# A change to a kernel

A Trainium2 kernel in raw Bass. Each change is traced through the code before it is run; then its result is given, and at the end why.

## The kernel

This version passes the check below. Parts that the changes do not touch are left out, as marked.

~~~python
from contextlib import ExitStack
import concourse.bass as bass
from concourse import mybir
F32, BF16 = mybir.dt.float32, mybir.dt.bfloat16
U32 = mybir.dt.uint32
ALU, ACT, AX = mybir.AluOpType, mybir.ActivationFunctionType, mybir.AxisListType
P = 128
EPS = 1e-5
# ... lines 9 to 22 stand in the diff
    SEQS = 4
    S = 2
    ROUNDS = B // (SEQS * S)
    N = SEQS * T
    KC, CH = 96, C // 96
    DI = A["out_w"].shape[1]
    MB = DI // P
    L = 3
# ... lines 31 to 37 left out
    SIDE = 2
    E, HD = 3, 64
    H, DH, HG = 12, 16, 4
    HGS = H // HG
# ... lines 42 to 52 stand in the diff
        primed = []
        def sem(name, prime=True):
            s = ctx.enter_context(nc.semaphore(name))
            if prime:
                primed.append(s)
            return s
# ... lines 59 to 121 left out
        k2, qc = ([part(1, s, 3)[:, m, :] for s in range(S)] for m in range(2))
        vv, mixed = ([arena[s][:, 2, x * SEQS * C:(x + 1) * SEQS * C].rearrange("p (b c) -> p b c", b=SEQS)
# ... lines 124 to 136 stand in the diff
        stored = sem("stored", False)
        bc_stored = [sem(f"bc_stored{s}", False) for s in range(S)]
        bc_loaded = [sem(f"bc_loaded{x}", False) for x in range(ROWS_B)]
        consts = sem("consts", False)
        consts_dve = sem("consts_dve", False)
        log_a_capped = sem("log_a_capped", False)
        log_a = sem("log_a", False)
        set_up = sem("set_up", False)
        rows_ready = sem("rows_ready", False)
        rows_picked = sem("rows_picked", False)
# ... lines 147 to 154 stand in the diff
        u_ready, gate_in, gate_ready = each("u_ready"), each("gate_in"), each("gate_ready")
        abs_ready, soft_ready, delta_ready, w_ready = each("abs_ready"), each("soft_ready"), each("delta_ready"), each("w_ready")
        y_ready = each("y_ready")
        top_in, top_out, qc_ready, max_ready = each("top_in"), each("top_out"), each("qc_ready"), each("max_ready")
# ... lines 159 to 165 left out
        dve_link = sem("dve_link")
        act_link = sem("act_link")
        weights = [
            (in_w[:, 0:2], A["in_w"].rearrange("l (k p) n -> p l k n", p=KC)),
            (in_w[:, 2], A["in_w2"].rearrange("(k p) n -> p k n", p=KC)),
            (norm_w[:], A["norm_w"].rearrange("l (k p) -> p l k", p=KC)),
            (conv_w[:, 0:2], A["conv_w"].rearrange("l (m p) o k -> p l m (o k)", p=P)),
            (conv_w[:, 2], A["conv_w2"].rearrange("(m p) o k -> p m (o k)", p=P)),
# ... lines 174 to 221 left out
        LOADED = 16 * (len(weights) + len(padded))
        ctx.enter_context(nc.allow_non_contiguous_dma(reason="small vectors, loaded once"))
# ... lines 224 to 257 stand in the diff
                    x, k = place[name]
                    wait_free(x, k + 1)
                def turn(name, src):
                    for k in range(CH):
                        tile, filled = fill(name + (k,))
# ... lines 263 to 279 left out
                def scan(s, l):
                    yield
                    yield
                    for n in range(NS):
# ... lines 284 to 289 stand in the diff
                                            start=n == 0, stop=n == NS - 1)
                        ins.then_inc(summed, 1)
                        yield
                def post(s, l):
                    yield
                    pe.wait_ge(y_ready[s], nth(i, L, l + 1))
                    for p in range(2):
                        tile, filled = fill(("out", s, l, p))
                        for b in range(2 * p, 2 * p + 2):
                            for m in range(MB):
                                ins = pe.matmul(tile[:, (b % 2) * C:(b % 2 + 1) * C], y[s][:, m, b * T:(b + 1) * T],
# ... lines 301 to 326 stand in the diff
                    yield
                    emptied(("x", s, l))
                    for m in range(MB):
                        tile, filled = fill(("dt", s, l, m))
                        pe.matmul(tile[:, :], dt_w[:, l, m * P:(m + 1) * P], x_dbl[s][0:R, :],
                                  start=True, stop=True).then_inc(filled, 1)
                        if m == 1:
                            yield
                    yield
                    yield
                    yield
                def turn_probs(name, score, s, t):
                    emptied(score)
                    tile, filled = fill(name)
                    for b in range(SEQS):
                        ins = pe.transpose(tile[:, b * P:(b + 1) * P], probs[s][t % 2][:, b, :], ident[:, :])
                    ins.then_inc(filled, 1)
                def weighted_values(name, turned_probs, s, t, first, width):
                    emptied(turned_probs)
                    tile, filled = fill(name)
                    for b in range(SEQS):
# ... lines 348 to 353 stand in the diff
                    yield
                    emptied(("gate", s, 0))
                    tile, filled = fill(("gate", s, 1))
# ... lines 357 to 365 left out
                            yield
# ... lines 367 to 373 stand in the diff
                        for b in range(SEQS):
                            at = slice(b * T, (b + 1) * T)
                            ins = pe.matmul(tile[:, at], q_[:, at], k_[:, at], start=False, stop=True, skip_group_check=True)
                        ins.then_inc(filled, 1)
# ... lines 378 to 392 stand in the diff
                    for k in range(CH):
                        emptied(("yT", s, k))
                    to_tokens(("proj", s), s, ep_w, ep_b)
                def heads(s):
# ... lines 397 to 404 left out
                    to_tokens(("v1", s), s, v_w, v_b)
# ... lines 406 to 427 stand in the diff
                    for k in range(CH):
                        emptied(("yT1", s, k))
                    to_tokens(("proj1", s), s, o_w, o_b)
                def mlp(s):
                    yield from norm(s, L + 2)
                    yield
                    turned(s, L + 2)
                    for m in range(FB):
                        from_xT(("hid", s, m), s, lambda k: ffn_wi[:, k, m * P:(m + 1) * P], P)
                        if m % 2:
                            yield
                    pe.wait_ge(hid_ready[s], nth(i, 1, 1))
                    for p in range(2):
                        tile, filled = fill(("ffn", s, p))
                        for b in range(2 * p, 2 * p + 2):
                            for m in range(FB):
                                ins = pe.matmul(tile[:, (b % 2) * C:(b % 2 + 1) * C], hid[s][:, m, b * T:(b + 1) * T],
# ... lines 445 to 452 stand in the diff
                sp.sem_inc(x, 1)
            sp.sem_inc(stored, 16)
            sp.dma_start(ids, A["ids"]).then_inc(ids_loaded, 16)
            for to, src in weights:
                sp.dma_start(to, src).then_inc(loaded, 16)
# ... lines 458 to 464 stand in the diff
                        if n == 0:
                            sp.wait_ge(bc_stored[s], i * (16 * L) + 16 * (l + 1))
                            sp.sem_inc(gate_sp, 1)
                        sp.wait_ge(weighed, nth(i, SCANS * NS, max(Q - ROWS_B + 1, 0)))
                        sp.sem_inc(gate_sp, 1)
                        sp.dma_start(bc[Q % ROWS_B][:, :, :], scratch[s:s + 1, :, n, :].broadcast_to([P, 2, N])
                                     ).then_inc(bc_loaded[Q % ROWS_B], 16)
                        yield
# ... lines 473 to 490 stand in the diff
                    yield
                def mlp(s):
                    for slot in range(6):
                        yield
                    for p in range(2):
                        x, k = place[("ffn", s, p)]
# ... lines 497 to 506 stand in the diff
            pool.memset(identb[:, :], 0.0)
# ... lines 508 to 518 left out
            def gather(s):
                for b in range(SEQS):
                    pool.indirect_dma_start(out=h[s][:, b, :], out_offset=None, in_=A["emb"][:, :],
                                            in_offset=bass.IndirectOffsetOnAxis(ap=rows_now[:, s, b:b + 1], axis=0)
                                            ).then_inc(gathered[s], 16)
            pool.wait_ge(rows_ready, 1)
            pool.tensor_copy(rows_now[:, :, :], rows[:, 0:S * SEQS].rearrange("p (s b) -> p s b", s=S)).then_inc(rows_picked, 1)
# ... lines 526 to 532 stand in the diff
                        if n == 0:
                            pool.wait_ge(w_ready[s], nth(i, L, l + 1))
                        pool.wait_ge(bc_loaded[Q % ROWS_B], i * (16 * SCANS * NS // ROWS_B) + 16 * (Q // ROWS_B + 1))
                        pool.wait_ge(summed, nth(i, SCANS * NS, max(Q - BUFS + 1, 0)))
                        pool.tensor_tensor(state[Q % BUFS][:, :, :], w[s][:, :, :],
                                           bc[Q % ROWS_B][:, 0:1, :].broadcast_to([P, MB, N]), ALU.mult).then_inc(input_ready, 1)
                        yield
# ... lines 540 to 554 stand in the diff
                def heads(s):
                    yield from norm(s, L + 1)
                def mlp(s):
                    yield from norm(s, L + 2)
                    for slot in range(4):
                        yield
                    for p in range(2):
                        x, k = place[("ffn", s, p)]
                        pool.wait_ge(free[x], nth(i, per_bank[x], k + 1))
                    pool.tensor_copy(rows_now[:, s, :], rows[:, bass.ds((i + 1) * (SEQS * S) + s * SEQS, SEQS)]
                                     ).then_inc(rows_picked, 1)
# ... lines 566 to 572 stand in the diff
        def _(act):
            act.wait_ge(loaded, LOADED)
            act.wait_ge(log_a_capped, 1)
# ... lines 576 to 587 stand in the diff
                    return bank[x], free[x]
                def emptied(name):
                    x, k = place[name]
                    act.wait_ge(free[x], nth(i, per_bank[x], k + 1))
                def copy(name, to, parts=P, func=ACT.Copy, **how):
                    tile, freed = take(name)
                    act.activation(to, tile[0:parts, :], func, **how).then_inc(freed, 1)
# ... lines 595 to 599 left out
                def scan(s, l):
                    for n in range(NS):
                        if n == 0:
                            act.wait_ge(delta_ready[s], nth(i, L, l + 1))
                        for d in range(MB):
                            X = chunk(s, l, n) * MB + d
                            act.wait_ge(scanned, nth(i, SCANS * NS * MB, max(X - DECAYS + 1, 0)))
                            act.activation(dA[X % DECAYS][:, :].rearrange("p (b t) -> p b t", t=T)[:, :, 1:T],
                                           delta[s][:, d, :].rearrange("p (b t) -> p b t", t=T)[:, :, 1:T],
                                           ACT.Exp, scale=decay[:, l, d, n:n + 1]).then_inc(exp_ready, 1)
                        yield
# ... lines 611 to 629 stand in the diff
                        emptied(("in", s, l, m))
# ... lines 631 to 643 left out
                    for m in range(1, MB):
                        emptied(("dt", s, l, m))
                    link(act.activation(soft_e[s][:, :, :], soft_e[s][:, :, :], ACT.Exp, scale=-1.0))
# ... lines 647 to 664 stand in the diff
                    act.wait_ge(top_in[s], nth(i, 2, 1))
                    act.activation(small[:, s, 1], small[:, s, 1], ACT.Exp).then_inc(top_out[s], 1)
                    yield
                    for m, (to, parts) in enumerate(((q01, P), (k01, P), (q2, HD), (k2, HD))):
                        copy(("qk", s, m), to[s][0:parts, :], parts, ACT.Identity, bias=qk_b[0:parts, m:m + 1])
                        if m == 1:
                            act.wait_ge(top_in[s], nth(i, 2, 2))
                            act.activation(small[:, s, 3], small[:, s, 3], ACT.Exp).then_inc(top_out[s], 1)
                        if m % 2:
# ... lines 674 to 687 stand in the diff
                def heads(s):
                    yield from norm(s, L + 1)
                    yield
                    for x in range(2 * HGS):
                        g = x % HGS
                        to, bias = ((qT, q_b), (kT, k_b))[x // HGS]
                        copy(("q", s, x), to[s][:, g, :], P, ACT.Identity, bias=bias[:, g:g + 1])
                        if x % 2:
# ... lines 696 to 709 stand in the diff
                def mlp(s):
                    yield from norm(s, L + 2)
                    yield
                    for m in range(FB):
                        copy(("hid", s, m), hid[s][:, m, :], P, ACT.Identity, bias=ffn_bi[:, m:m + 1])
                        if m == FB - 1:
                            for x in range(FB - 2, FB):
                                emptied(("hid", s, x))
                            act.activation(hid[s][:, :, :], hid[s][:, :, :], ACT.Gelu).then_inc(hid_ready[s], 1)
                            act.preload_act_table_set(EXP_SET)
# ... lines 720 to 727 stand in the diff
            dve.memset(k_w[:, :, :, :], 0.0)
# ... lines 729 to 742 left out
            for l in range(2):
                for k in range(CH):
                    dve.tensor_scalar(in_w[:, l, k, :], in_w[:, l, k, :], norm_w[:, l, k:k + 1], None, ALU.mult)
# ... lines 746 to 757 stand in the diff
                    return bank[x], free[x]
                def emptied(name):
                    x, k = place[name]
                    dve.wait_ge(free[x], nth(i, per_bank[x], k + 1))
# ... lines 762 to 766 left out
                def scan(s, l):
# ... lines 768 to 771 left out
                    for n in range(NS):
                        Q = chunk(s, l, n)
# ... lines 774 to 785 left out
                def post(s, l):
                    dve.wait_ge(summed, nth(i, SCANS * NS, chunk(s, l, NS)))
                    dve.wait_ge(gate_ready[s], nth(i, L, l + 1))
                    for d in range(MB):
                        dve.scalar_tensor_tensor(out=y[s][:, d, :], in0=u[s][:, d, :], scalar=skip[:, l, d:d + 1],
                                                 in1=y_sum[d][:, :], op0=ALU.mult, op1=ALU.add).then_inc(y_free, 1)
# ... lines 792 to 804 stand in the diff
                    dve.sem_inc(gate_dve, 1)
# ... lines 806 to 808 left out
                    if stage < 2:
                        link(dve.tensor_tensor(mean_sq[:, s, :], mean_var[:, s, :, 0], mean_var[:, s, :, 0], ALU.mult))
                        dve.scalar_tensor_tensor(out=var[:, s, :], in0=mean_sq[:, s, :], scalar=EPS, in1=mean_var[:, s, :, 1],
                                                 op0=ALU.add, op1=ALU.add).then_inc(var_ready[s], 1)
# ... lines 813 to 819 stand in the diff
                        else:
                            ins = dve.tensor_scalar(xn[s][:, b, :], h[s][:, b, :], mean_var[:, s, b, 0:1], rstd[:, s, b:b + 1],
# ... lines 822 to 828 stand in the diff
                        acc = conv[s][:, m, :].rearrange("p (b t) -> p b t", t=T)
                        link(dve.tensor_scalar(acc, x, conv_w[:, l, m, 3:4], conv_b[:, l, m:m + 1], ALU.mult, ALU.add))
                        for lag in range(1, 4):
# ... lines 832 to 834 left out
                            if lag < 3:
# ... lines 836 to 844 stand in the diff
                                                  in1=soft_l[s][:, :, :], op0=ALU.mult, op1=ALU.max))
                    dve.tensor_tensor(delta[s][:, :, :], soft_l[s][:, :, :], soft_r[s][:, :, :], ALU.add).then_inc(delta_ready[s], 1)
# ... lines 847 to 855 stand in the diff
                    def spread(x):
                        return x.unsqueeze(2).broadcast_to([P, SEQS, E])
                    yield
                    tile, freed = take(("gate", s, 1))
# ... lines 860 to 891 left out
                    link(dve.scalar_tensor_tensor(out=acc[:, :, 1:T], in0=x[:, :, 0:T - 1], scalar=ec_w[:, 0:1],
                                                  in1=acc[:, :, 1:T], op0=ALU.mult, op1=ALU.add))
# ... lines 894 to 913 stand in the diff
                    for p in range(2):
                        emptied(("proj", s, p))
# ... lines 916 to 935 stand in the diff
                    for p in range(2):
                        emptied(("proj1", s, p))
                    yield from norm(s, L + 2)
                    for slot in range(4):
                        yield
                    dve.wait_ge(stored, i * (16 * S) + (16 * s + 16))
                    for p in range(2):
                        tile, freed = take(("ffn", s, p))
# ... lines 944 to 951 stand in the diff
    "dt_b": "L0_tok_dt_proj_b", "A_log": "L0_tok_A_log", "D": "L0_tok_D", "out_w": "L0_tok_out_proj_w",
# ... lines 953 to 979 left out
~~~

## The check

Each version is built for the chip and then run in the instruction-level simulator with its race detector on. The run must end, and the outputs must be finite and agree with the reference within bounds. A version can fail by a data race, a semaphore race, a deadlock, NaN or inf, wrong values, a read of memory that it has not written, or a refusal by the build. The simulator fills memory that was never written with NaN and refuses most reads of bytes that still belong to an earlier tile. The race detector takes semaphore waits and drains, with what follows from them, as order. Queue order serves between TensorE's matmuls and transposes, except in the row-tile case below; on another engine it does not order a compute instruction's write after an earlier compute instruction's read, whatever the distance. It also counts as data races, when nothing orders them, two engines on one PSUM bank and 32-partition quadrant, reads included; two matmuls from different row tiles of one tiling mode into one bank and quadrant; and two Pool instructions in which different Q7 cores both read or both write the same 16 partitions, the cores being counted from each operand's start partition. A wait on an engine's compute instruction covers its earlier compute instructions. Most reads of SBUF or PSUM bytes last written under another tensor's name are refused, padding included.

## Change 1, to the kernel above

~~~diff
--- before.py
+++ after.py
@@ -9,14 +9,19 @@
 MASKED = -3.0e38
 LARGEST_LOG = 80.0
 EXP_SET = "natural_log_exp_and_others"
-DVE_LINKS = 188
-ACT_LINKS = 6
+DVE_LINKS = (14, 188)
+ACT_LINKS = (1, 6)
 def nth(i, per, k):
     return i * per + (k + 1)
 def side_by_side(*tasks):
     tasks = list(tasks)
     while tasks:
         tasks = [task for task in tasks if next(task, "ended") != "ended"]
+def lasting(slots, task):
+    for slot in range(slots):
+        next(task, None)
+        yield
+    assert next(task, "ended") == "ended"
 def tower(nc, A, out, scratch):
     B, T = 128, 128
     V, C = A["emb"].shape
@@ -42,11 +47,16 @@
     HID = A["ffn_wi"].shape[1]
     FB = HID // P
     STAGES = L + 3
+    UNITS = 4
     GATHER = 16 * SEQS
-    TILES = S * (STAGES * CH + L * (2 * MB + 1 + MB + 2) + (2 + 4 + 2 + 3 * E + CH + 2)
-                 + (2 * HGS + 2 + 3 * H + CH + 2) + (FB + 2))
-    place = {}
-    per_bank = [len(range(x, TILES, SIDE)) for x in range(SIDE)]
+    BANKS = SIDE + MB
+    FIRST = CH + 3 * MB + 1
+    SCORES = (S - 1) * E + S * H
+    SIDES = S * (STAGES * CH + L * (2 * MB + 1 + MB + 2) + (2 + 4 + 2 + 3 * E + CH + 2)
+                 + (2 * HGS + 2 + 3 * H + CH + 2) + (FB + 2)) - SCORES
+    per_bank = [len(range(x, SIDES, SIDE)) for x in range(SIDE)] + [SCORES // MB] * MB
+    assert SCORES % MB == 0 and FIRST % SIDE == 0
+    places = {"first": {}, "loop": {}}
     with ExitStack() as ctx:
         def sb(name, shape, dt=F32):
             return ctx.enter_context(nc.sbuf_tensor(name, shape, dt))
@@ -124,13 +134,13 @@
                       for s in range(S)] for x in range(2))
         probs, probsT = ([[part(a, s, 3)[:, x, :].rearrange("p (b k) -> p b k", k=P) for x in range(2)]
                           for s in range(S)] for a in (3, 4))
-        neg_max, row_max, den, rden, coef = (sb(name, [P, S, 2, SEQS])
+        neg_max, row_max, den, rden, coef = (sb(name, [P, S, UNITS, SEQS])
                                              for name in ("neg_max", "row_max", "den", "rden", "coef"))
         qT, kT = ([part(a, s, HGS) for s in range(S)] for a in range(2))
         hid = [arena[s][:, 3:5, :].rearrange("p a (m n) -> p (a m) n", n=N) for s in range(S)]
         dA = [ctx.enter_context(nc.psum_tensor(f"dA{x}", [P, N], F32)) for x in range(DECAYS)]
         y_sum = [ctx.enter_context(nc.psum_tensor(f"y_sum{d}", [P, N], F32)) for d in range(MB)]
-        bank = [ctx.enter_context(nc.psum_tensor(f"side{x}", [P, 512], F32)) for x in range(SIDE)]
+        bank = [ctx.enter_context(nc.psum_tensor(f"side{x}", [P, 512], F32)) for x in range(SIDE)] + y_sum
         loaded = sem("loaded", False)
         ids_loaded = sem("ids_loaded", False)
         gathered = [sem(f"gathered{s}", False) for s in range(S)]
@@ -147,8 +157,8 @@
         gate_pool = sem("gate_pool", False)
         gate_dve = sem("gate_dve", False)
         gate_sp = sem("gate_sp", False)
-        full = [sem(f"full{x}") for x in range(SIDE)]
-        free = [sem(f"free{x}") for x in range(SIDE)]
+        full = [sem(f"full{x}") for x in range(BANKS)]
+        free = [sem(f"free{x}") for x in range(BANKS)]
         def each(name):
             return [sem(f"{name}{s}") for s in range(S)]
         var_ready, rstd_ready, xn_ready = each("var_ready"), each("rstd_ready"), each("xn_ready")
@@ -224,34 +234,50 @@
         block = ctx.enter_context(nc.Block())
         def chunk(s, l, n):
             return (l * S + s) * NS + n
-        def phases(scan, post, norm, before, experts, heads, mlp, scan_last=False):
+        def phases(part_, scan, post, norm, before, experts, heads, mlp, scan_last=False):
             def beside(*tasks):
                 side_by_side(*(reversed(tasks) if scan_last else tasks))
-            def onward(s, l):
+            def onward(s, l, ahead=0):
                 if l:
                     yield from post(s, l - 1)
-                yield from norm(s, l)
+                yield from norm(s, l, ahead)
                 yield
-                yield from (before(s, l) if l < L else experts(s))
-            side_by_side(onward(0, 0))
+                yield from (before(s, l, ahead) if l < L else experts(s))
+            def to_the_next():
+                yield from lasting(24, heads(0))
+                yield from lasting(7, mlp(0))
+                yield from lasting(13, onward(0, 0, ahead=1))
+            def to_the_end():
+                yield from lasting(18, onward(1, L))
+                yield from lasting(24, heads(1))
+                yield from lasting(7, mlp(1))
+            if part_ == "first":
+                side_by_side(onward(0, 0))
+                return
             for l in range(L):
                 beside(scan(0, l), onward(1, l))
                 beside(scan(1, l), onward(0, l + 1))
-            side_by_side(heads(0), onward(1, L))
-            side_by_side(heads(1), mlp(0))
-            side_by_side(mlp(1))
+            side_by_side(to_the_next(), to_the_end())
         @block.tensor
         def _(pe):
             pe.wait_ge(set_up, 1)
             pe.wait_ge(consts, 2)
-            with pe.Fori(0, ROUNDS) as i:
-                waited = [0] * SIDE
+            placed = {"side": 0, "scores": 0}
+            def program(part_, i):
+                place = places[part_]
+                waited = [0] * BANKS
                 def wait_free(x, tiles):
                     if tiles > waited[x] or not tiles:
                         pe.wait_ge(free[x], nth(i, per_bank[x], tiles))
                     waited[x] = max(tiles, waited[x])
                 def fill(name):
-                    x, k = place[name] = len(place) % SIDE, len(place) // SIDE
+                    x, k = place[name] = placed["side"] % SIDE, placed["side"] // SIDE
+                    placed["side"] += 1
+                    wait_free(x, k)
+                    return bank[x], full[x]
+                def fill_sum(name):
+                    x, k = place[name] = SIDE + placed["scores"] % MB, placed["scores"] // MB
+                    placed["scores"] += 1
                     wait_free(x, k)
                     return bank[x], full[x]
                 def emptied(name):
@@ -284,6 +310,8 @@
                         Q = chunk(s, l, n)
                         pe.wait_ge(weighed, nth(i, SCANS * NS, Q + 1))
                         for d in range(MB):
+                            if n == 0 and l == s == 0:
+                                wait_free(SIDE + d, 0)
                             if n == 0:
                                 pe.wait_ge(y_free, nth(i, SCANS * MB, (l * S + s - 1) * MB + d + 1 if l or s else 0))
                             ins = pe.matmul(y_sum[d][:, :], ident[:, :], state[Q % BUFS][:, d, :],
@@ -301,26 +329,26 @@
                                                 out_w[:, l, m, :], start=m == 0, stop=m == MB - 1)
                         ins.then_inc(filled, 1)
                     yield
-                def norm(s, stage):
-                    yield
-                    yield
-                    pe.wait_ge(xn_ready[s], nth(i, STAGES, stage + 1))
+                def norm(s, stage, ahead=0):
+                    yield
+                    yield
+                    pe.wait_ge(xn_ready[s], nth(i, STAGES, ahead * STAGES + stage + 1))
                     turn(("xT", s, stage), xn[s])
                 def turned(s, stage):
                     for k in range(CH):
                         emptied(("xT", s, stage, k))
-                def before(s, l):
+                def before(s, l, ahead=0):
                     turned(s, l)
                     def inner(m):
                         from_xT(("in", s, l, m), s, lambda k: in_w[:, l, k, m * P:(m + 1) * P], P)
-                    inner(0)
-                    inner(1)
-                    yield
-                    for m in range(2, 2 * MB):
-                        inner(m)
+                    for slot in range(MB + 1):
+                        if slot < MB:
+                            inner(slot)
+                        if slot:
+                            inner(MB + slot - 1)
                         yield
                     tile, filled = fill(("x", s, l))
-                    pe.wait_ge(u_ready[s], nth(i, L, l + 1))
+                    pe.wait_ge(u_ready[s], nth(i, L, ahead * L + l + 1))
                     for m in range(MB):
                         ins = pe.matmul(tile[0:XD, :], x_w[:, l, m, :], u[s][:, m, :], start=m == 0, stop=m == MB - 1)
                     ins.then_inc(filled, 1)
@@ -348,6 +376,19 @@
                         ins = pe.matmul(tile[:, b * width:(b + 1) * width], probsT[s][t % 2][:, b, :],
                                         vv[s][:, b, first:first + width], start=True, stop=True)
                     ins.then_inc(filled, 1)
+                def attend(s, count, tag, t0, width, lead, scores):
+                    for q in range(count + 2 + lead):
+                        if lead and q < count:
+                            scores(q)
+                        a = q - 1 - lead
+                        if 0 <= a < count:
+                            turn_probs(("pT" + tag, s, a), ("score" + tag, s, a), s, t0 + a)
+                        a = q - 2 - lead
+                        if 0 <= a < count:
+                            weighted_values(("av" + tag, s, a), ("pT" + tag, s, a), s, t0 + a, a * width, width)
+                        if not lead and q < count:
+                            scores(q)
+                        yield
                 def experts(s):
                     turned(s, L)
                     from_xT(("gate", s, 0), s, lambda k: gate1_w[:, k, :], 32)
@@ -367,7 +408,7 @@
                     to_tokens(("v", s), s, ev_w, ev_b)
                     yield
                     def expert_scores(e):
-                        tile, filled = fill(("score", s, e))
+                        tile, filled = (fill_sum if s else fill)(("score", s, e))
                         pe.matmul(tile[:, :], identb[:, :], causal[:, :, :].rearrange("p b k -> p (b k)"),
                                   start=True, stop=False, skip_group_check=True)
                         q_, k_ = ((qc[s][0:HD], k01[s][0:HD]), (q01[s][HD:P], k01[s][HD:P]), (q2[s][0:HD], k2[s][0:HD]))[e]
@@ -378,15 +419,7 @@
                     pe.wait_ge(qc_ready[s], nth(i, 1, 1))
                     for p in range(2):
                         emptied(("v", s, p))
-                    expert_scores(0)
-                    yield
-                    for e in range(E):
-                        if e + 1 < E:
-                            expert_scores(e + 1)
-                        turn_probs(("pT", s, e), ("score", s, e), s, e)
-                        yield
-                        weighted_values(("av", s, e), ("pT", s, e), s, e, e * HD, HD)
-                        yield
+                    yield from attend(s, E, "", 0, HD, s, expert_scores)
                     emptied(("av", s, E - 1))
                     turn(("yT", s), mixed[s])
                     yield
@@ -406,22 +439,14 @@
                     yield
                     def head_scores(a):
                         rows_, g = slice(32 * (a % HG), 32 * (a % HG) + 32), a // HG
-                        tile, filled = fill(("score1", s, a))
+                        tile, filled = fill_sum(("score1", s, a))
                         for b in range(SEQS):
                             at = slice(b * T, (b + 1) * T)
                             ins = pe.matmul(tile[:, at], qT[s][rows_, g, at], kT[s][rows_, g, at], start=True, stop=True)
                         ins.then_inc(filled, 1)
                     for p in range(2):
                         emptied(("v1", s, p))
-                    head_scores(0)
-                    yield
-                    for a in range(H):
-                        if a + 1 < H:
-                            head_scores(a + 1)
-                        turn_probs(("pT1", s, a), ("score1", s, a), s, E + a)
-                        yield
-                        weighted_values(("av1", s, a), ("pT1", s, a), s, E + a, a * DH, DH)
-                        yield
+                    yield from attend(s, H, "1", E, DH, 1, head_scores)
                     emptied(("av1", s, H - 1))
                     turn(("yT1", s), mixed[s])
                     yield
@@ -445,8 +470,11 @@
                                                 ffn_wo[:, m, :], start=m == 0, stop=m == FB - 1)
                         ins.then_inc(filled, 1)
                     yield
-                phases(scan, post, norm, before, experts, heads, mlp, scan_last=True)
-                assert len(place) == TILES, f"TILES = {len(place)}"
+                phases(part_, scan, post, norm, before, experts, heads, mlp, scan_last=True)
+            program("first", 0)
+            with pe.Fori(0, ROUNDS) as i:
+                program("loop", i)
+            assert len(places["first"]) == FIRST and placed["side"] == FIRST + SIDES and placed["scores"] == SCORES
         @block.sync
         def _(sp):
             for x in primed:
@@ -458,7 +486,8 @@
             sp.wait_ge(consts_dve, 1)
             for to, src in padded:
                 sp.dma_start(to, src).then_inc(loaded, 16)
-            with sp.Fori(0, ROUNDS) as i:
+            def program(part_, i):
+                place = places[part_]
                 def scan(s, l):
                     for n in range(NS):
                         Q = chunk(s, l, n)
@@ -473,18 +502,16 @@
                 def post(s, l):
                     yield
                     yield
-                def norm(s, stage):
-                    yield
-                    yield
-                def before(s, l):
-                    for slot in range(7):
+                def norm(s, stage, ahead=0):
+                    yield
+                    yield
+                def before(s, l, ahead=0):
+                    for slot in range(5):
                         yield
                     x, k = place[("x", s, l)]
                     sp.wait_ge(free[x], nth(i, per_bank[x], k + 1))
                     sp.sem_inc(gate_sp, 1)
                     sp.dma_start(scratch[s].rearrange("a n t -> (a n) t"), x_dbl[s][R:XD, :]).then_inc(bc_stored[s], 16)
-                    for slot in range(3):
-                        yield
                 def experts(s):
                     yield
                 def heads(s):
@@ -497,10 +524,13 @@
                         sp.wait_ge(free[x], nth(i, per_bank[x], k + 1))
                         sp.sem_inc(gate_sp, 1)
                     sp.dma_start(out.rearrange("(g b) t c -> g t b c", b=SEQS)[i * S + s], result[:, :, :]).then_inc(stored, 16)
-                phases(scan, post, norm, before, experts, heads, mlp)
+                phases(part_, scan, post, norm, before, experts, heads, mlp)
+            program("first", 0)
+            with sp.Fori(0, ROUNDS) as i:
+                program("loop", i)
             sp.wait_ge(stored, 16 * S * ROUNDS + 16)
             for s in range(S):
-                sp.wait_ge(bc_stored[s], 16 * L * ROUNDS)
+                sp.wait_ge(bc_stored[s], 16 * (L * ROUNDS + (s == 0)))
         @block.gpsimd
         def _(pool):
             pool.memset(ident[:, :], 0.0)
@@ -526,7 +556,8 @@
             pool.wait_ge(rows_picked, 1)
             for s in range(S):
                 gather(s)
-            with pool.Fori(0, ROUNDS) as i:
+            def program(part_, i):
+                place = places[part_]
                 def scan(s, l):
                     for n in range(NS):
                         Q = chunk(s, l, n)
@@ -540,15 +571,15 @@
                 def post(s, l):
                     yield
                     yield
-                def norm(s, stage):
-                    pool.wait_ge(var_ready[s], nth(i, STAGES, stage + 1))
+                def norm(s, stage, ahead=0):
+                    pool.wait_ge(var_ready[s], nth(i, STAGES, ahead * STAGES + stage + 1))
                     pool.tensor_tensor(rstd[:, s, :], var[:, s, :], power[:, :], ALU.pow).then_inc(rstd_ready[s], 1)
                     yield
                     yield
-                def before(s, l):
-                    for slot in range(10):
-                        yield
-                    pool.wait_ge(delta_ready[s], nth(i, L, l + 1))
+                def before(s, l, ahead=0):
+                    for slot in range(9):
+                        yield
+                    pool.wait_ge(delta_ready[s], nth(i, L, ahead * L + l + 1))
                     pool.tensor_tensor(w[s][:, :, :], delta[s][:, :, :], u[s][:, :, :], ALU.mult).then_inc(w_ready[s], 1)
                 def experts(s):
                     yield
@@ -566,7 +597,10 @@
                     pool.wait_ge(rows_picked, i * S + (s + 2))
                     pool.sem_inc(gate_pool, 1)
                     gather(s)
-                phases(scan, post, norm, before, experts, heads, mlp)
+                phases(part_, scan, post, norm, before, experts, heads, mlp)
+            program("first", 0)
+            with pool.Fori(0, ROUNDS) as i:
+                program("loop", i)
             for s in range(S):
                 pool.wait_ge(gathered[s], GATHER * (ROUNDS + 1))
         @block.scalar
@@ -576,12 +610,13 @@
             act.activation(decay[:, :, :, :], decay[:, :, :, :], ACT.Exp).then_inc(log_a, 1)
             act.wait_ge(set_up, 1)
             act.preload_act_table_set(EXP_SET)
-            with act.Fori(0, ROUNDS) as i:
-                links = [0]
+            def program(part_, i):
+                place = places[part_]
+                links = [0 if part_ == "first" else ACT_LINKS[0]]
                 def link(ins):
                     links[0] += 1
                     ins.then_inc(act_link, 1)
-                    act.wait_ge(act_link, nth(i, ACT_LINKS, links[0]))
+                    act.wait_ge(act_link, nth(i, ACT_LINKS[1], links[0]))
                 def take(name):
                     x, k = place[name]
                     act.wait_ge(full[x], nth(i, per_bank[x], k + 1))
@@ -611,19 +646,18 @@
                 def post(s, l):
                     yield
                     yield
-                def norm(s, stage):
+                def norm(s, stage, ahead=0):
                     yield
                     yield
                     for k in range(CH):
                         copy(("xT", s, stage, k), xT[s][:, k, :], KC)
-                def before(s, l):
-                    yield
+                def before(s, l, ahead=0):
                     yield
                     for m in range(MB):
                         copy(("in", s, l, MB + m), gate[s][:, m, :])
                         if m < MB - 1:
                             yield
-                    for m in range(MB - 2, MB):
+                    for m in range(1, MB):
                         emptied(("in", s, l, m))
                     act.activation(u[s][:, :, :], conv[s][:, :, :], ACT.Silu).then_inc(u_ready[s], 1)
                     for m in range(2 * MB - 2, 2 * MB):
@@ -647,18 +681,24 @@
                     act.activation(soft_l[s][:, :, :], soft_e[s][:, :, :], ACT.Ln, bias=1.0).then_inc(soft_ready[s], 1)
                     yield
                     yield
-                def exps(name, s, t, scale, before_):
+                def exps(name, s, t, scale):
                     tile, freed = take(name)
                     act.wait_ge(max_ready[s], nth(i, E + H, t + 1))
-                    if before_:
-                        emptied(before_)
                     for b in range(SEQS):
                         ins = act.activation(probs[s][t % 2][:, b, :], tile[:, b * P:(b + 1) * P], ACT.Exp,
-                                             bias=neg_max[:, s, t % 2, b:b + 1], scale=scale,
-                                             accum_out=den[:, s, t % 2, b:b + 1])
+                                             bias=neg_max[:, s, t % UNITS, b:b + 1], scale=scale,
+                                             accum_out=den[:, s, t % UNITS, b:b + 1])
                     ins.then_inc(freed, 1)
-                def copy_probs(name, s, t):
-                    copy(name, probsT[s][t % 2][:, :, :].rearrange("p b k -> p (b k)"))
+                def attend(s, count, tag, t0, width, lead):
+                    for q in range(count + 2 + lead):
+                        if lead and 0 <= q - 1 < count:
+                            exps(("score" + tag, s, q - 1), s, t0 + q - 1, width ** -0.5)
+                        a = q - 1 - lead
+                        if 0 <= a < count:
+                            copy(("pT" + tag, s, a), probsT[s][(t0 + a) % 2][:, :, :].rearrange("p b k -> p (b k)"))
+                        if not lead and q < count:
+                            exps(("score" + tag, s, q), s, t0 + q, width ** -0.5)
+                        yield
                 def experts(s):
                     copy(("gate", s, 0), g1[s][:, :], 32, ACT.Relu, bias=gate1_b[:, 0:1])
                     yield
@@ -674,14 +714,7 @@
                             yield
                     copy_values(("v", s), s)
                     yield
-                    exps(("score", s, 0), s, 0, HD ** -0.5, None)
-                    yield
-                    for e in range(E):
-                        if e + 1 < E:
-                            exps(("score", s, e + 1), s, e + 1, HD ** -0.5, ("av", s, e - 1) if e else None)
-                        copy_probs(("pT", s, e), s, e)
-                        yield
-                        yield
+                    yield from attend(s, E, "", 0, HD, s)
                     for k in range(CH):
                         copy(("yT", s, k), xT[s][:, k, :], KC)
                     yield
@@ -696,14 +729,7 @@
                             yield
                     copy_values(("v1", s), s)
                     yield
-                    exps(("score1", s, 0), s, E, DH ** -0.5, None)
-                    yield
-                    for a in range(H):
-                        if a + 1 < H:
-                            exps(("score1", s, a + 1), s, E + a + 1, DH ** -0.5, ("av1", s, a - 1) if a else None)
-                        copy_probs(("pT1", s, a), s, E + a)
-                        yield
-                        yield
+                    yield from attend(s, H, "1", E, DH, 1)
                     for k in range(CH):
                         copy(("yT1", s, k), xT[s][:, k, :], KC)
                     yield
@@ -720,8 +746,12 @@
                         if m % 2:
                             yield
                     yield
-                phases(scan, post, norm, before, experts, heads, mlp)
-                assert links[0] == ACT_LINKS, f"ACT_LINKS = {links[0]}"
+                phases(part_, scan, post, norm, before, experts, heads, mlp)
+                return links[0] - (0 if part_ == "first" else ACT_LINKS[0])
+            first_links = program("first", 0)
+            with act.Fori(0, ROUNDS) as i:
+                loop_links = program("loop", i)
+            assert (first_links, loop_links) == ACT_LINKS, f"ACT_LINKS = {first_links, loop_links}"
         @block.vector
         def _(dve):
             dve.memset(q_w[:, :, :, :], 0.0)
@@ -746,12 +776,13 @@
             dve.wait_ge(log_a, 1)
             dve.tensor_scalar(decay[:, :, :, :], decay[:, :, :, :], -1.0, None, ALU.mult).then_inc(set_up, 1)
             dve.wait_ge(consts, 2)
-            with dve.Fori(0, ROUNDS) as i:
-                links = [0]
+            def program(part_, i):
+                place = places[part_]
+                links = [0 if part_ == "first" else DVE_LINKS[0]]
                 def link(ins):
                     links[0] += 1
                     ins.then_inc(dve_link, 1)
-                    dve.wait_ge(dve_link, nth(i, DVE_LINKS, links[0]))
+                    dve.wait_ge(dve_link, nth(i, DVE_LINKS[1], links[0]))
                 def take(name):
                     x, k = place[name]
                     dve.wait_ge(full[x], nth(i, per_bank[x], k + 1))
@@ -792,13 +823,13 @@
                     dve.wait_ge(y_free, nth(i, SCANS * MB, (l * S + s + 1) * MB))
                     dve.tensor_tensor(y[s][:, :, :], y[s][:, :, :], gate[s][:, :, :], ALU.mult).then_inc(y_ready[s], 1)
                     yield
-                    yield
                     residual(("out", s, l), s)
                     for p in range(2):
                         emptied(("out", s, l, p))
-                def norm(s, stage):
+                    yield
+                def norm(s, stage, ahead=0):
                     if stage == 0:
-                        dve.wait_ge(gathered[s], i * GATHER + GATHER)
+                        dve.wait_ge(gathered[s], i * GATHER + (1 + ahead) * GATHER)
                     for b in range(SEQS):
                         ins = dve.bn_stats(stats[:, s, b, :], h[s][:, b, :])
                     link(ins)
@@ -813,7 +844,7 @@
                     else:
                         dve.tensor_scalar(var[:, s, :], mean_var[:, s, :, 1], EPS, None, ALU.add).then_inc(var_ready[s], 1)
                     yield
-                    dve.wait_ge(rstd_ready[s], nth(i, STAGES, stage + 1))
+                    dve.wait_ge(rstd_ready[s], nth(i, STAGES, ahead * STAGES + stage + 1))
                     for b in range(SEQS):
                         if stage < 2:
                             ins = dve.tensor_scalar(xn[s][:, b, :], h[s][:, b, :], rstd[:, s, b:b + 1], None, ALU.mult)
@@ -822,7 +853,7 @@
                                                     ALU.subtract, ALU.mult)
                     ins.then_inc(xn_ready[s], 1)
                     yield
-                def before(s, l):
+                def before(s, l, ahead=0):
                     for m in range(MB):
                         tile, freed = take(("in", s, l, m))
                         x = tile[:, :].rearrange("p (b t) -> p b t", t=T)
@@ -836,9 +867,9 @@
                                 link(ins)
                         ins.then_inc(freed, 1)
                         yield
-                    for slot in range(6):
-                        yield
-                    dve.wait_ge(soft_ready[s], nth(i, L, l + 1))
+                    for slot in range(5):
+                        yield
+                    dve.wait_ge(soft_ready[s], nth(i, L, ahead * L + l + 1))
                     link(dve.scalar_tensor_tensor(out=soft_e[s][:, :, :], in0=soft_e[s][:, :, :], scalar=-2.0,
                                                   in1=soft_e[s][:, :, :], op0=ALU.add, op1=ALU.mult))
                     link(dve.scalar_tensor_tensor(out=soft_l[s][:, :, :], in0=soft_e[s][:, :, :], scalar=-0.5,
@@ -847,9 +878,29 @@
                     yield
                 def maxima(name, s, t, scale):
                     tile, freed = take(name)
-                    link(dve.tensor_reduce(row_max[:, s, t % 2, :], tile[:, :].rearrange("p (b k) -> p b k", k=P), AX.X, ALU.max))
-                    dve.tensor_scalar(neg_max[:, s, t % 2, :], row_max[:, s, t % 2, :], -scale, None,
-                                      ALU.mult).then_inc(max_ready[s], 1)
+                    at = (slice(None), s, t % UNITS)
+                    link(dve.tensor_reduce(row_max[at], tile[:, :].rearrange("p (b k) -> p b k", k=P), AX.X, ALU.max))
+                    dve.tensor_scalar(neg_max[at], row_max[at], -scale, None, ALU.mult).then_inc(max_ready[s], 1)
+                def attend(s, count, tag, t0, width, lead, weights=None):
+                    def normalise(a):
+                        tile, freed = take(("av" + tag, s, a))
+                        at = (slice(None), s, (t0 + a) % UNITS)
+                        over = rden[at]
+                        link(dve.reciprocal(rden[at], den[at]))
+                        if weights is not None:
+                            over = coef[at]
+                            link(dve.tensor_tensor(coef[at], rden[at], weights[:, :, a], ALU.mult))
+                        dve.tensor_tensor(mixed[s][:, :, a * width:(a + 1) * width],
+                                          tile[:, 0:SEQS * width].rearrange("p (b d) -> p b d", b=SEQS),
+                                          over.unsqueeze(2).broadcast_to([P, SEQS, width]), ALU.mult).then_inc(freed, 1)
+                    for q in range(count + 2 + lead):
+                        if lead and q < count:
+                            maxima(("score" + tag, s, q), s, t0 + q, width ** -0.5)
+                        if 0 <= q - 2 - lead < count:
+                            normalise(q - 2 - lead)
+                        if not lead and q < count:
+                            maxima(("score" + tag, s, q), s, t0 + q, width ** -0.5)
+                        yield
                 def experts(s):
                     s_ = [small[:, s, x] for x in range(16)]
                     s1 = [small1[:, s, x] for x in range(4)]
@@ -894,20 +945,7 @@
                     dve.scalar_tensor_tensor(out=acc[:, :, 0:T - 1], in0=x[:, :, 1:T], scalar=ec_w[:, 2:3],
                                              in1=acc[:, :, 0:T - 1], op0=ALU.mult, op1=ALU.add).then_inc(qc_ready[s], 1)
                     yield
-                    maxima(("score", s, 0), s, 0, HD ** -0.5)
-                    yield
-                    for e in range(E):
-                        if e + 1 < E:
-                            maxima(("score", s, e + 1), s, e + 1, HD ** -0.5)
-                        yield
-                        tile, freed = take(("av", s, e))
-                        at = (slice(None), s, e % 2)
-                        link(dve.reciprocal(rden[at], den[at]))
-                        link(dve.tensor_tensor(coef[at], rden[at], s_[9][:, :, e], ALU.mult))
-                        dve.tensor_tensor(mixed[s][:, :, e * HD:(e + 1) * HD],
-                                          tile[:, 0:SEQS * HD].rearrange("p (b d) -> p b d", b=SEQS),
-                                          coef[at].unsqueeze(2).broadcast_to([P, SEQS, HD]), ALU.mult).then_inc(freed, 1)
-                        yield
+                    yield from attend(s, E, "", 0, HD, s, s_[9])
                     yield
                     residual(("proj", s), s)
                 def heads(s):
@@ -916,20 +954,7 @@
                     yield from norm(s, L + 1)
                     for slot in range(5):
                         yield
-                    maxima(("score1", s, 0), s, E, DH ** -0.5)
-                    yield
-                    for a in range(H):
-                        t = E + a
-                        if a + 1 < H:
-                            maxima(("score1", s, a + 1), s, t + 1, DH ** -0.5)
-                        yield
-                        tile, freed = take(("av1", s, a))
-                        at = (slice(None), s, t % 2)
-                        link(dve.reciprocal(rden[at], den[at]))
-                        dve.tensor_tensor(mixed[s][:, :, a * DH:(a + 1) * DH],
-                                          tile[:, 0:SEQS * DH].rearrange("p (b d) -> p b d", b=SEQS),
-                                          rden[at].unsqueeze(2).broadcast_to([P, SEQS, DH]), ALU.mult).then_inc(freed, 1)
-                        yield
+                    yield from attend(s, H, "1", E, DH, 1)
                     yield
                     residual(("proj1", s), s)
                 def mlp(s):
@@ -944,8 +969,12 @@
                         dve.tensor_tensor(result[:, 2 * p:2 * p + 2, :], h[s][:, 2 * p:2 * p + 2, :],
                                           tile[:, 0:2 * C].rearrange("p (b c) -> p b c", b=2), ALU.add).then_inc(freed, 1)
                     yield
-                phases(scan, post, norm, before, experts, heads, mlp)
-                assert links[0] == DVE_LINKS, f"DVE_LINKS = {links[0]}"
+                phases(part_, scan, post, norm, before, experts, heads, mlp)
+                return links[0] - (0 if part_ == "first" else DVE_LINKS[0])
+            first_links = program("first", 0)
+            with dve.Fori(0, ROUNDS) as i:
+                loop_links = program("loop", i)
+            assert (first_links, loop_links) == DVE_LINKS, f"DVE_LINKS = {first_links, loop_links}"
 _INS = {
     "ids": "x", "emb": "L0_tok_emb", "norm_w": "L0_tok_norm_w", "in_w": "L0_tok_in_proj_w",
     "conv_w": "L0_tok_conv_w", "conv_b": "L0_tok_conv_b", "x_w": "L0_tok_x_proj_w", "dt_w": "L0_tok_dt_proj_w",
~~~

### Trace

1. Hunks in order.
   - Header: `DVE_LINKS`, `ACT_LINKS` become pairs; `lasting` is added.
   - Counts: `FIRST`, `SCORES`, `SIDES`, `per_bank`, two place maps, `UNITS = 4`.
   - Buffers: `neg_max`, `row_max`, `den`, `rden`, `coef` get 4 units; `bank` appends `y_sum`; `full`/`free` grow to 5.
   - `phases`: `onward(0,0)` runs once before the loop, then at each round's end with `ahead=1`; the tail becomes two long tasks.
   - PE: `fill_sum`, a scan wait on `free`, `before` with paired inners, `attend`.
   - SP and Pool: slots, ahead counts, final `bc_stored`.
   - ACT: `attend`, with the `emptied(av)` waits gone.
   - DVE: `post` yield moved, `attend`, ahead counts.

2. Tile counts. `conv_w` and the arena views give MB = 3, and CH = 2. FIRST = 2+9+1 = 12; the first part fills xT 2, in 6, x 1, dt 3 = 12, six per side bank. The loop's first tile has k = 6 and waits `free[0] >= i*per_bank[0] + 7`: prime 1, six first tiles, i full rounds. SCORES = 1*3 + 2*12 = 27, nine per `y_sum` bank. SIDES is therefore odd. Does the alternation break between rounds? The loop body is traced once, so each round starts on bank 0, which gets one tile more than bank 1; `len(range(x, SIDES, SIDE))` gives exactly that. Closed.

3. Ahead counts.
   - `var_ready[0]`: prime 1, first part 1, 6i from earlier rounds, stages 1..5, then the ahead one: 6i+8. The wait is `nth(i, STAGES, ahead * STAGES + stage + 1)` = 6i+6+1+1. Equal.
   - `u_ready[0]`: 1+1+3i+2+1 = 3i+5 = `nth(i, L, L+1)`.
   - `gathered[0]`: the initial gather plus i+1 from `mlp(0)` gives (i+2)*GATHER, as waited.
   - `bc_stored[0]` before scan(0,l): 16*(1+3i+l), as waited; the final count is 16*(L*ROUNDS+1).
   - Gate and abs code in left-out lines is not visible, so nothing rests on it.

4. Links. The first part on DVE: three in norm stage 0 (one of them in a left-out line, inferred), 3 per channel block = 9, two for softplus: 14. Loop totals stay 188, since the moved `before(0,0)` is replaced by the ahead one. Starting at 14, the wait is i*188+links+1. ACT: 1 for the first part, 6 per round. Closed.

5. `y_sum` reuse. Can a head score overwrite a sum DVE still reads? The last sum is read in `post(1, L-1)`, slot 0 of `to_the_end`. PE's own post waits `y_ready[1]` in slot 1. `heads(0)` reaches its first `fill_sum` around slot 7, later in the PE queue. `y_ready` comes after DVE's three reads (`y_free` is waited first). Ordered. `experts(0)` runs beside a scan, but `(fill_sum if s else fill)` keeps it on side banks. In the next round, scan(0,0) calls `wait_free(SIDE + d, 0)`, i.e. `free >= 9i+1`, all earlier score tiles freed. For i=1 that is 10: prime plus nine. ACT increments it after waiting `max_ready`, so the DVE read is covered too. No bank conflict.

6. Row tiles. Heads use rows 0, 32, 64, 96 in rotation on one of three banks. Are two row tiles unordered in one bank? Each refill waits `free` of the bank's previous score, which ACT gives only after `full` from its last matmul. Within one score tile, all four matmuls use one row group. Closed.

7. `attend`, lead 1, slot q. PE: scores(q), pT(q-2), av(q-3). ACT: exps(q-1), copy pT(q-2). DVE: maxima(q), normalise(q-3).
   - `probs[t%2]`: exps(q-1) overwrites what transpose q-3 read. ACT copied pT(q-3) in slot q-1 after `full`. Ordered.
   - `probsT[t%2]`: copy pT(a) overwrites what av(a-2) read. PE issued av(a-2) in slot a+1 and transpose a in slot a+2; the Trainium skill's TensorE page says matmuls complete in program order, so `full` for pT(a) covers it. The removed `emptied(av)` is not needed.

8. The same for lead 0. Slot q on PE: pT(q-1), av(q-2), scores(q). Copy pT(a) waits transpose a in slot a+1; av(a-2) was in slot a. exps(q) follows copy pT(q-1), which follows transpose q-2. Ordered.

9. Statistics, four units. maxima(q) writes `neg_max[t%4]`, last read by exps(q-4). DVE ran normalise(q-4) in slot q-1, after `full` of av(q-4), which follows pT(q-4) and exps(q-4). `den`: exps(t) waits maxima(t), which follows normalise(t-4) on DVE, and that wait covers earlier DVE work. `rden`: the reciprocal rewrites it after several link waits that cover the earlier read. `row_max` reuse follows the same chain. Exactly four units are needed and present.

10. Deadlock in the tail, `heads(0)` (A) beside `experts(1)` (B). Score tiles go A,B,A,B over three banks. A(q) reuses B(q-2)'s bank, freed by ACT in slot q-1. B(q) reuses A(q-1)'s bank, freed by ACT's first act in slot q, needing only maxima A(q-1). Side tiles in a slot: A.pT, A.av, B.pT, B.av. B.pT waits A.pT's copy in the same slot, and B.av waits normalise A, before which DVE needs only A's score already issued. No cycle. With A alone, A(q) waits A(q-3). Free.

11. `before` slots. PE: in0; in1,in3; in2,in4; in5; x in slot 4. DVE takes in0..2 in slots 0..2, ACT takes in3..5 in slots 1..3, then Silu gives `u_ready` before PE's slot 4. `emptied` for m=1,2 covers the last DVE convolution, hence m=0. SP waits for x in slot 5, after that slot's scan load. DVE's delta comes in slot 8, Pool's w in slot 9. Lengths: PE 3+9 = 12, DVE 3+3+5+1 = 12, against 13.

12. Other `lasting` asserts. Visible heads: DVE 2+5+15+1 = 23 ≤ 24; PE 2+1+3+1+15+1 = 23 from inferred yields. mlp: 7 = 7 with six hidden blocks. `onward(1, L)` has left-out yields in `experts`; 18 cannot be recounted fully. Too small a value would stop the build, but nothing printed shows one.

13. `post` on DVE: residual moves to slot 1, where PE issues `out` after `y_ready`; then norm in slot 2, after `emptied` waited the residual. PE waits `xn_ready` in slot 4, DVE gives it in slot 3. Closed.

14. Shared and drained data. `result` keeps its order: mlp(0) at slot 24, mlp(1) at 42, `stored` waits unchanged. In the last round the ahead part computes on the extra gathered rows; that gather already ran in the earlier code, and its results go to no output. `scratch[0]` is rewritten long after its readers' `bc_loaded` was waited.

15. Weighing. No fault is found. The riskiest new access is the score matmul into `y_sum`; it closes with PE's `y_ready` wait in `post` one way and `wait_free(SIDE + d, 0)` the other. Residual risk lies in left-out ahead waits and hidden slot counts. The forecast is a pass.

Verdict before the run: it passes the check (chance of passing: 84 in 100).

### Result

The version passed the check.

## Why change 1 passed

A near version deadlocked:

~~~text
DeadlockException: Deadlock detected!
simulate(): machine quiescent with 13 timeline(s) still parked — deadlock:
  Core 0: DVE waits for PL, PL waits for DVE.
  The program has branches, so an instruction said to be still to come may never run.
  Core 0: DVE is stuck at I-8633 (TensorScalarPtr, kernel.py:850): rstd_ready1 (Sem134) is 4 and must be >= 5. PL I-3175 (TensorTensor, kernel.py:573) adds 1 on each pass of its loop, and PL is stuck in that loop at I-3733; 5 more instructions would add to it.
  Core 0: PL is stuck at I-3733 (TensorTensor, kernel.py:573): var_ready0 (Sem131) is 6 and must be >= 7. DVE I-6584 (TensorScalarPtr, kernel.py:840) adds 
~~~

From that version to this one (the hunks that bear on the fault; 7 others are left out):

~~~diff
--- before.py
+++ after.py
@@ -18,4 +18,9 @@
     while tasks:
         tasks = [task for task in tasks if next(task, "ended") != "ended"]
+def lasting(slots, task):
+    for slot in range(slots):
+        next(task, None)
+        yield
+    assert next(task, "ended") == "ended"
 def tower(nc, A, out, scratch):
     B, T = 128, 128
@@ -240,11 +245,11 @@
                 yield from (before(s, l, ahead) if l < L else experts(s))
             def to_the_next():
-                yield from heads(0)
-                yield from mlp(0)
-                yield from onward(0, 0, ahead=1)
+                yield from lasting(24, heads(0))
+                yield from lasting(7, mlp(0))
+                yield from lasting(13, onward(0, 0, ahead=1))
             def to_the_end():
-                yield from onward(1, L)
-                yield from heads(1)
-                yield from mlp(1)
+                yield from lasting(18, onward(1, L))
+                yield from lasting(24, heads(1))
+                yield from lasting(7, mlp(1))
             if part_ == "first":
                 side_by_side(onward(0, 0))
~~~

The easiest place to break was the Pool queue in the merged tail. `heads(0)` on Pool is only `norm`, two slots. On DVE it also has five empty slots and fifteen of `attend`. `yield from lasting(24, heads(0))` makes it last 24 slots on every engine, so Pool issues `mlp(0)`'s norm in slot 24, long after `norm(1, L)` in slot 2. `lasting(18, onward(1, L))` likewise puts `heads(1)`'s norm in slot 18 everywhere.

The near version had plain `yield from heads(0)`. On Pool, `mlp(0)`'s norm then came in slot 2 and, since `to_the_next()` is stepped first, ahead of `norm(1, L)`. Its wait in the first round is nth(0, 6, 6) = 7 on `var_ready0`, which stood at 6: one prime and stages 0 to 4. DVE needed `rstd_ready1` >= 5, that is nth(0, 6, 4), stage L of sequence group 1. It stood at 4 and only the Pool instruction queued behind could raise it. DVE reaches `mlp(0)`'s statistics only after that wait. Both numbers match the message.

The rule comes from the code and the message: each queue issues in program order, so norms shared by DVE and Pool must stand in one compatible order on both. Seven other hunks differ and are not printed; the heading of the diff counts them as not bearing on the fault. Padding alone, without them: not run.

On a chip. No chip run of this version is shown, and a pass in the simulator leaves that open.

The trace in hindsight. The forecast was right, but its reasons missed the main risk. Step 10 tested the tail for deadlock only among PE, ACT and DVE over score and side tiles, and never placed Pool's norms in their queue. Step 12 treated `lasting` as an assertion that might stop the build, not as what keeps Pool level with DVE. Steps 5, 7, 8, 9 and 11 close the PSUM, probability, statistics and slot questions; four units are indeed needed for `den` with lead 1. MB = 3 in step 2, one norm link in step 4, PE's heads count in steps 5 and 12 and the `experts` length in step 12 rested on left-out lines or inference. The pass settles the asserts, link counts and hidden ahead waits.

To carry over. When generator tasks are chained side by side across engines, write down the slot of each handshake on every queue, the engine with the shortest task included, and check that two engines which wait on each other meet their shared handshakes in one compatible order, with no cycle of waits.
